# A change to a kernel

A Trainium2 kernel in Tile. Each change is traced through the code before it is run; then its result is given, and at the end why.

## The inputs

From the reference program:

~~~python
kernel_name = 'mk_adaln_ffn_d1_seqx_r2_fff9f0'
~~~

The reference program's inputs, by name, type and shape:

~~~text
x: float32 [4, 1024, 512]
cond_256: float32 [4, 128]
L0_cond_q_right: float32 [4, 128]
L0_cond_spectral_gate: float32 [1, 1, 1, 128]
L0_ffn_gate_w: float32 [8, 512]
L0_ffn_fc1_w: float32 [8, 2048, 512]
L0_ffn_fc1_b: float32 [8, 1, 2048]
L0_ffn_fc2_w: float32 [8, 2048, 512]
L0_ffn_fc2_b: float32 [8, 1, 512]
~~~

## The kernel

This version passes the check below. Parts that the changes do not touch are left out, as marked.

~~~python
from contextlib import ExitStack
import concourse.bass as bass
import concourse.tile as tile
from concourse import mybir
from concourse.ap import dram_disjoint_views
from concourse.masks import make_identity, make_upper_triangular
from concourse._compat import with_exitstack
F32 = mybir.dt.float32
BF16 = mybir.dt.bfloat16
F16 = mybir.dt.float16
I32 = mybir.dt.int32
AF = mybir.ActivationFunctionType
ALU = mybir.AluOpType
AX = mybir.AxisListType
PSUM = bass.MemoryType.PSUM
P = 128
D = 512
NJ = 4
E = 8
K = 2
H = 2048
N = 4096
NT = N // P
CAP = K * (N // E)
NS = E * CAP // P
HALF = 512
PER = HALF // P
NG = 4
HG = H // NG
HB = HG // 2
NHC = H // P
DB = D // 2
EPS = 1e-8
CW = 32
QT = P // CW
SIGN_L = ((1, -1, -1, -1), (1, 1, -1, 1), (1, 1, 1, -1), (1, -1, 1, 1))
SIGN_R = ((1, 1, 1, 1), (-1, 1, -1, 1), (-1, 1, 1, -1), (-1, -1, 1, 1))
@with_exitstack
def kernel_body(
    ctx: ExitStack,
    tc: tile.TileContext,
    x: bass.AP,
    xq: bass.AP,
    xt: bass.AP,
    small: bass.AP,
    b1: bass.AP,
    w1: bass.AP,
    w2: bass.AP,
    b2: bass.AP,
    out: bass.AP,
):
    nc = tc.nc
    V = nc.vector
    const = ctx.enter_context(tc.tile_pool(name="const", bufs=1))
    wpool = ctx.enter_context(tc.tile_pool(name="wpool", bufs=2))
    wsum = ctx.enter_context(tc.tile_pool(name="wsum", bufs=1))
    dram = ctx.enter_context(tc.tile_pool(name="dram", bufs=1, space=bass.MemoryType.DRAM))
    choice = dram.tile([N, 4], F32, name="choice")
    q_sb = const.tile([P, 33 + NJ * E], F32, name="q_sb")
    gw_sb = q_sb[:, 33:].rearrange("p (i e) -> p i e", e=E)
    b1_sb = const.tile([P, E, NHC], F32, name="b1_sb")
    nc.sync.dma_start(q_sb, small)
    nc.scalar.dma_start(b1_sb, b1)
    ident = const.tile([P, P], F32, name="ident")
    picked = const.tile([P, NT, 4], F32, name="picked")
    M = const.tile([P, NJ, NJ], F32, name="M")
    slot_tok = const.tile([P, NS], I32, name="slot_tok")
    slot_add = const.tile([P, NS], I32, name="slot_add")
    slot_cho = const.tile([P, NS], I32, name="slot_cho")
    quarter = const.tile([P, NS, QT], I32, name="quarter")
    def load_w1(k):
        e, g = divmod(k, NG)
        w = wpool.tile([P, 2, 2, 2, HB], F32, tag="w1", name=f"w1_{k}")
        nc.sync.dma_start(w, w1[e, g])
        return w
    def load_w2(k):
        e, g = divmod(k, NG)
        w = wpool.tile([P, 2, 2, D], F32, tag="w2", name=f"w2_{k}")
        nc.sync.dma_start(
            w, w2[e, g * HG : (g + 1) * HG, :].rearrange("(a c p) d -> p a c d", p=P, c=2)
        )
        return w
    def sums(pool, tag, k, shape, b11, b12, b21, b22, minus=False):
        t = [pool.tile(shape, F32, tag=f"{tag}{i}", name=f"{tag}{i}_{k}") for i in range(4)]
        G = nc.gpsimd
        steps = [
            lambda: G.tensor_tensor(t[0], b12, b11, ALU.subtract),
            lambda: G.tensor_tensor(t[1], b22, t[0], ALU.subtract),
            lambda: G.tensor_tensor(t[2], *((b12, b22) if minus else (b22, b12)), ALU.subtract),
            lambda: G.tensor_tensor(t[3], b21, t[1], ALU.subtract),
        ]
        return [b11, b21, b22, t[3], t[0], t[1], t[2]], steps
    def left1(k, w):
        s = [wsum.tile([P, 2, HB], F32, tag=f"s{i}", name=f"s{i}_{k}") for i in range(4)]
        G = nc.gpsimd
        steps = [
            lambda: G.tensor_tensor(s[0], w[:, 1, 0], w[:, 1, 1], ALU.add),
            lambda: G.tensor_tensor(s[1], s[0], w[:, 0, 0], ALU.subtract),
            lambda: G.tensor_tensor(s[2], w[:, 0, 0], w[:, 1, 0], ALU.subtract),
            lambda: G.tensor_tensor(s[3], w[:, 0, 1], s[1], ALU.subtract),
        ]
        return [w[:, 0, 0], w[:, 0, 1], s[3], w[:, 1, 1], s[0], s[1], s[2]], steps
    HS = HALF // 2
    def left_sub(k, n, block):
        G = nc.gpsimd
        t = wsum.tile([P, 4, P], F32, tag=f"sub{n}", name=f"sub{n}_{k}")
        def b(m, c):
            return block[:, c, m * P : (m + 1) * P]
        steps = [
            lambda: G.tensor_tensor(t[:, 0], b(1, 0), b(1, 1), ALU.add),
            lambda: G.tensor_tensor(t[:, 1], t[:, 0], b(0, 0), ALU.subtract),
            lambda: G.tensor_tensor(t[:, 2], b(0, 0), b(1, 0), ALU.subtract),
            lambda: G.tensor_tensor(t[:, 3], b(0, 1), t[:, 1], ALU.subtract),
        ]
        return [b(0, 0), b(0, 1), t[:, 3], b(1, 1), t[:, 0], t[:, 1], t[:, 2]], steps
    def right_sub(pool, e, n, block):
        t = pool.tile([P, 4, HS], F32, tag=f"xsub{n}", name=f"xsub{n}_{e}")
        def b(c, h):
            return block[:, c, h * HS : (h + 1) * HS]
        steps = [
            lambda: V.tensor_tensor(t[:, 0], b(0, 1), b(0, 0), ALU.subtract),
            lambda: V.tensor_tensor(t[:, 1], b(1, 1), t[:, 0], ALU.subtract),
            lambda: V.tensor_tensor(t[:, 2], b(1, 1), b(0, 1), ALU.subtract),
            lambda: V.tensor_tensor(t[:, 3], b(1, 0), t[:, 1], ALU.subtract),
        ]
        return [b(0, 0), b(1, 0), b(1, 1), t[:, 3], t[:, 0], t[:, 1], t[:, 2]], steps
    def right2(k, w):
        return sums(
            wsum,
            "t",
            k,
            [P, 2, DB],
            w[:, 0, :, :DB],
            w[:, 0, :, DB:],
            w[:, 1, :, :DB],
            w[:, 1, :, DB:],
            minus=True,
        )
    KE = K * E
    TG = 16
    GROUPS = NT // TG
    TC = 8
    BIG = 1.5 * 2.0**23
    PT = CAP // P
    WIDE = 40.0
    with ExitStack() as rctx:
        rctx.enter_context(tc.manual_schedule())
        rp = rctx.enter_context(tc.tile_pool(name="rp", bufs=1))
        xp = rctx.enter_context(tc.tile_pool(name="xp", bufs=GROUPS * NJ))
        gp = rctx.enter_context(tc.tile_pool(name="gp", bufs=2))
        oh = rctx.enter_context(tc.tile_pool(name="oh", bufs=2))
        rps = rctx.enter_context(tc.tile_pool(name="rps", bufs=2, space=PSUM))
        tps = rctx.enter_context(tc.tile_pool(name="tps", bufs=1, space=PSUM))
        def bank(pool, tag, n=""):
            return pool.tile([P, 512], F32, tag=tag, name=f"{tag}{n}")
        xb = {}
        for g in range(GROUPS):
            for j in range(NJ):
                xb[g, j] = xp.tile([P, QT, TG * CW], F32, tag="xb", name=f"xb{g}_{j}")
                nc.sync.dma_start(xb[g, j], xt[g, j])
        w1_next, w2_next = load_w1(0), load_w2(0)
        sign = rp.tile([P, 2, NJ, NJ], F32, name="sign")
# ... lines 163 to 168 left out
        eps = rp.tile([P, 1], F32, name="eps")
        V.memset(eps, EPS)
        PK = 2
        Gw = rp.tile([P, PK, NJ, CW], F32, name="Gw")
        V.memset(Gw, 0.0)
        make_identity(nc, ident)
        upper = rp.tile([P, P], BF16, name="upper")
        make_upper_triangular(nc, upper, 1.0, diag=False)
        ones = rp.tile([P, P], BF16, name="ones")
        nc.gpsimd.memset(ones, 1.0)
        def iota(shape, pattern, base, mult, name):
            i = rp.tile(shape, I32, name=name + "_i")
            nc.gpsimd.iota(i, pattern=pattern, base=base, channel_multiplier=mult)
            return i
        MID = N // 2
        TILES = [P, E, PT]
# ... lines 185 to 196 left out
        SUM = 4
        PAD = TG - SUM
        cnt = [
            [rp.tile([P, PAD + TG + 1, KE], BF16, name=f"cnt{g}_{i}") for i in range(3)]
# ... lines 201 to 206 left out
        ss = rp.tile([P, 2], F32, name="ss")
        sq = rp.tile([P, 2, NJ], F32, name="sq")
        for s in range(2):
            nc.scalar.activation(sq[:, s], q4[:, s, 0, :], AF.Square, accum_out=ss[:, s : s + 1])
        rt = rp.tile([P, 2], F32, name="rt")
        nc.scalar.activation(rt, ss, AF.Sqrt, bias=eps)
        LR = rp.tile([P, 2, NJ, NJ], F32, name="LR")
        V.tensor_tensor(LR, q4, sign, ALU.mult)
        CUBE = [P, NJ, NJ, NJ]
        prod = rp.tile(CUBE, F32, name="prod")
        V.tensor_tensor(
            prod,
            LR[:, 0].unsqueeze(2).to_broadcast(CUBE),
            LR[:, 1].rearrange("p k j -> p j k").unsqueeze(1).to_broadcast(CUBE),
            ALU.mult,
        )
        V.tensor_reduce(M, prod, AX.X, ALU.add)
        GC = [P, NJ, E, NJ]
        gprod = rp.tile(GC, F32, name="gprod")
        V.tensor_tensor(
            gprod,
            M.rearrange("p i j -> p j i").unsqueeze(2).to_broadcast(GC),
            gw_sb.rearrange("p i e -> p e i").unsqueeze(1).to_broadcast(GC),
            ALU.mult,
        )
        G = rp.tile([P, NJ, E], F32, name="G")
        V.tensor_reduce(G, gprod, AX.X, ALU.add)
        rr = rp.tile([P, 2], F32, name="rr")
        V.reciprocal(rr, rt)
        rt2 = rp.tile([P, 2], F32, name="rt2")
# ... lines 237 to 239 left out
        norm = rp.tile([P, 1], F32, name="norm")
# ... lines 241 to 244 left out
        rev = rp.tile([P, E], F32, name="rev")
        V.tensor_copy(rev, rev_i)
        mid = (P - 1) / 2
        lane = rp.tile([P, P, TC, K], F16, name="lane")
        tile_no = rp.tile([P, E, PT, TC, K], F16, name="tile_no")
        for k in range(K):
            lane_f = rp.tile([P, P], F32, name=f"lane_f{k}")
            V.tensor_copy(lane_f, lane_i[k])
            V.tensor_scalar(
                lane[:, :, :, k],
                lane_f.unsqueeze(2).to_broadcast([P, P, TC]),
                -mid,
                None,
                ALU.add,
            )
            tile_f = rp.tile(TILES, F32, name=f"tile_f{k}")
            V.tensor_copy(tile_f, tile_i[k])
            V.tensor_copy(
                tile_no[:, :, :, :, k].rearrange("p e s t -> p (e s) t"),
                tile_f.rearrange("p e s -> p (e s)").unsqueeze(2).to_broadcast([P, NS, TC]),
            )
        tile_no = tile_no.rearrange("p e s t k -> p (e s) (t k)")
        lane = lane.rearrange("p a t k -> p a (t k)")
        tok_f = rp.tile([P, NT], F32, name="tok_f")
        V.tensor_copy(tok_f, tok_i)
        tok_no = rp.tile([P, NT, K], F16, name="tok_no")
        V.tensor_copy(tok_no, tok_f.unsqueeze(2).to_broadcast([P, NT, K]))
        place = rp.tile([P, PT], F32, name="place")
        V.tensor_copy(place, place_i)
        spread = rp.tile([P, QT, QT, CW], F32, name="spread")
        V.tensor_copy(
            spread,
            ident.rearrange("p (q w) -> p q w", w=CW).unsqueeze(2).to_broadcast([P, QT, QT, CW]),
        )
        base = rp.tile([P, 1], F32, name="base")
        for c in range(QT):
            V.memset(base[c * CW : (c + 1) * CW], float(c * N))
        T8 = [P, TG, E]
        revb = rev.unsqueeze(1).to_broadcast(T8)
        lg = {}
        second = rp.tile([P, NT], F32, name="second")
        rank_first = rp.tile([P, NT, K], F32, name="rank_first")
        tok_ps = bank(tps, "tok_ps")[:, : K * NS].rearrange("p (k s) -> p k s", k=K)
        BK = TG // PK
        lt_ps = [bank(rps, "lt", g)[:, : BK * CW] for g in range(GROUPS)]
        def logits(g, js):
            for j in js:
                for s in range(PK):
                    for c in range(QT):
                        nc.tensor.matmul(
                            lt_ps[g][c * CW : (c + 1) * CW],
                            lhsT=Gw[:, s, j, :],
                            rhs=xb[g, j][:, c, s * BK * CW : (s + 1) * BK * CW],
                            start=j == 0 and s == 0,
                            stop=j == NJ - 1 and s == PK - 1,
                            tile_position=(0, c * CW),
                            skip_group_check=True,
                        )
        def turned(g):
            t = gp.tile([P, BK, CW], F32, tag="lt", name=f"lts{g}")
            V.transpose(t.rearrange("p t w -> p (t w)"), lt_ps[g])
            lg[g] = t[:, :, : PK * E].rearrange("p b (s e) -> p s b e", s=PK)
        def choose(g):
            ts = slice(g * TG, (g + 1) * TG)
            mask = cnt[g][0][:, PAD : PAD + TG].rearrange("p t (k e) -> p t k e", k=K)
            def over_e(a):
                return a.unsqueeze(2).to_broadcast(T8)
            mx = gp.tile([P, TG], F32, tag="mx", name=f"mx{g}")
            V.tensor_reduce(mx.rearrange("p (s b) -> p s b", s=PK), lg[g], AX.X, ALU.max)
            d = gp.tile(T8, F32, tag="d", name=f"d{g}")
            V.tensor_tensor(
                d.rearrange("p (s b) e -> p s b e", s=PK),
                lg[g],
                mx.rearrange("p (s b) -> p s b", s=PK)
                .unsqueeze(3)
                .to_broadcast([P, PK, BK, E]),
                ALU.subtract,
            )
            ex = gp.tile(T8, F32, tag="ex", name=f"ex{g}")
            nc.scalar.activation(ex, d, AF.Exp)
            q = gp.tile(T8, F32, tag="q", name=f"q{g}")
            V.scalar_tensor_tensor(q, d, 0.0, revb, ALU.is_equal, ALU.mult)
            for k in range(K):
# ... lines 328 to 330 left out
                if k == 0:
                    V.scalar_tensor_tensor(ex, mask[:, :, 0, :], -2.0, ex, ALU.mult, ALU.add)
                    V.tensor_reduce(second[:, ts], ex, AX.X, ALU.max)
                    q = gp.tile(T8, F32, tag="q", name=f"q1{g}")
# ... lines 335 to 347 left out
        rank_ps = {}
        def rank(g):
            flat = bank(rps, "rank", g)[:, : TG * KE]
            rank_ps[g] = flat.rearrange("p (t c) -> p t c", c=KE)
# ... lines 352 to 361 left out
        def places(g):
            each = [P, TG, K]
            r = gp.tile([P, TG, KE], F32, tag="r", name=f"r{g}")
# ... lines 365 to 367 left out
            loc = gp.tile(each, F32, tag="loc", name=f"loc{g}")
            V.tensor_reduce(loc, r.rearrange("p t (k e) -> p t k e", k=K), AX.X, ALU.add)
            h = gp.tile(each, F32, tag="h", name=f"h{g}")
            V.tensor_scalar(h, loc, 1.0 / P, BIG, ALU.mult, ALU.add)
            V.tensor_scalar(h, h, BIG, None, ALU.subtract)
            lo = gp.tile(each, F16, tag="lo", name=f"lo{g}")
            hi = gp.tile(each, F16, tag="hi", name=f"hi{g}")
# ... lines 375 to 379 left out
        A, W = {}, {}
        def one_hots(g, c, hi, lo, parts=1, by_tile=True):
# ... lines 382 to 386 left out
            B = oh.tile(of_tile, F16, tag="B", name=f"B{g}_{c}")
            W[g, c] = oh.tile(of_tile, F16, tag="W", name=f"W{g}_{c}")
            A[g, c] = oh.tile([P, P, TC * K], F16, tag="A", name=f"A{g}_{c}")
# ... lines 390 to 408 left out
        def tokens(g, c):
            for t in range(TC):
                for k in range(K):
                    nc.tensor.matmul(
                        tok_ps[:, k, :],
                        lhsT=A[g, c][:, :, t * K + k],
                        rhs=W[g, c][:, :, t * K + k],
                        start=g == 0 and c == 0 and t == 0 and k == 0,
                        stop=g == GROUPS - 1 and c == TG // TC - 1 and t == TC - 1,
                        skip_group_check=True,
                    )
        last = GROUPS - 1
# ... lines 421 to 423 left out
        logits(last, range(NJ // 2))
        rank(0)
        logits(last, range(NJ // 2, NJ))
        at = places(0)
        one_hots(0, 0, *at)
        tokens(0, 0)
        turned(last)
        choose(last)
        tot_ps = bank(rps, "rank", NT)[:, :KE]
        for n in range(0, TG + 1, SUM):
            c = cnt[last][2][:, PAD + n]
            nc.tensor.matmul(tot_ps, lhsT=ones, rhs=c, start=n == 0, stop=n == TG)
        total = rp.tile([P, KE], F32, name="total")
        nc.scalar.copy(total, tot_ps)
        rank(last)
        one_hots(0, 1, *at)
        tokens(0, 1)
        SE = [P, E, PT]
        placed = place.unsqueeze(1).to_broadcast(SE)
        left = [rp.tile(SE, F32, name=f"left{k}") for k in range(K)]
        has = rp.tile([P, K, E, PT], F32, name="has")
        any_ = rp.tile(SE, F32, name="any")
        has0 = has[:, 0]
        def of_e(k):
            return total[:, k * E : (k + 1) * E].unsqueeze(2).to_broadcast(SE)
        Q = nc.gpsimd
        Q.tensor_tensor(left[0], of_e(0), placed, ALU.subtract)
        Q.tensor_scalar(has0, left[0], 0.5, None, ALU.is_ge)
        Q.tensor_scalar(has[:, 1], has0, -1.0, 1.0, ALU.mult, ALU.add)
        Q.tensor_tensor(left[1], of_e(1), placed, ALU.add)
        Q.tensor_scalar(left[1], left[1], CAP - 0.5, None, ALU.is_ge)
        Q.tensor_tensor(any_, has0, left[1], ALU.add)
        Q.tensor_scalar(any_, any_, 0.5, -float(N), ALU.is_ge, ALU.mult)
        at = places(last)
        one_hots(last, 0, *at, parts=2)
        tokens(last, 0)
        one_hots(last, 1, *at, parts=2, by_tile=False)
        tokens(last, 1)
        any_ = any_.rearrange("p e s -> p (e s)")
        tok = rp.tile([P, K, NS], F32, name="tok")
        V.tensor_tensor(tok, tok_ps, has.rearrange("p k e s -> p k (e s)"), ALU.mult)
        tokf = rp.tile([P, NS], F32, name="tokf")
        V.scalar_tensor_tensor(slot_tok, tok[:, 0], float(MID), tok[:, 1], ALU.add, ALU.add)
        V.scalar_tensor_tensor(tokf, tok[:, 0], float(MID), tok[:, 1], ALU.add, ALU.add)
        V.scalar_tensor_tensor(slot_add, any_, float(N), tokf, ALU.add, ALU.add)
        quarter_ps = bank(rps, "rank", NT + 1)[:, : QT * NS].rearrange("p (q s) -> p q s", q=QT)
        for c in range(QT):
            nc.tensor.matmul(
                quarter_ps[:, c],
                lhsT=spread[:, c].rearrange("p q w -> p (q w)"),
                rhs=tokf,
                start=True,
                stop=True,
            )
        den = rp.tile([P, NT], F32, name="den")
        V.tensor_scalar(den, second, 1.0, None, ALU.add)
        V.reciprocal(picked[:, :, 0], den)
        V.tensor_tensor(picked[:, :, 1], second, picked[:, :, 0], ALU.mult)
        V.tensor_copy(picked[:, :, 2:], rank_first)
        V.tensor_scalar(quarter.rearrange("p s q -> p q s"), quarter_ps, base, None, ALU.add)
        t = rp.tile([P, NS], F32, name="t")
        V.tensor_scalar(t, tokf, -(P - 1) / 2, 1.0 / P, ALU.add, ALU.mult)
        V.tensor_scalar(t, t, BIG, None, ALU.add)
        V.tensor_scalar(t, t, BIG, None, ALU.subtract)
        u = rp.tile([P, NS], F32, name="u")
        V.scalar_tensor_tensor(u, t, -float(P), tokf, ALU.mult, ALU.add)
        V.scalar_tensor_tensor(u, u, float(NT), t, ALU.mult, ALU.add)
        V.tensor_copy(slot_cho, u)
    hp = ctx.enter_context(tc.tile_pool(name="hp", bufs=1))
    vp = ctx.enter_context(tc.tile_pool(name="vp", bufs=3))
    xdp = ctx.enter_context(tc.tile_pool(name="xdp", bufs=2))
    xtp = ctx.enter_context(tc.tile_pool(name="xtp", bufs=1))
    xgp = ctx.enter_context(tc.tile_pool(name="xgp", bufs=1))
    op = ctx.enter_context(tc.tile_pool(name="op", bufs=1))
    ap = ctx.enter_context(tc.tile_pool(name="ap", bufs=1))
    sp = ctx.enter_context(tc.tile_pool(name="sp", bufs=2))
    ps_x = ctx.enter_context(tc.tile_pool(name="ps_x", bufs=1, space=PSUM))
    ps_1 = ctx.enter_context(tc.tile_pool(name="ps_1", bufs=4, space=PSUM))
    ps_2 = ctx.enter_context(tc.tile_pool(name="ps_2", bufs=3, space=PSUM))
    SLOTS = CAP // P
    LEFT, RIGHT = slice(0, DB), slice(DB, D)
    STORED = (0, 1, 4, 5, 2, 3, 6, 7)
    NK = E * NG
    LAG = 2
    slots_of = [xgp.tile([P, PER, D], F32, name=f"rows{half}") for half in range(2)]
    def gather(e, st, src, at):
        t = slots_of[at // PER][:, at % PER]
        s = e * SLOTS + st
        nc.gpsimd.indirect_dma_start(
            out=t,
            out_offset=None,
            in_=src,
            in_offset=bass.IndirectOffsetOnAxis(ap=slot_tok[:, s : s + 1], axis=0),
        )
        return t
    def bank1(name):
        return ps_1.tile([P, HALF], F32, tag="p1", name=name)
    beside = [hp.tile([P, 3, 2, HALF], F32, name=f"beside{i}") for i in range(2)]
    unused = [hp.tile([P, 2, HALF], F32, name=f"hidden{i}") for i in range(5)]
    stored, turned_of = {}, {}
    out_of = dram_disjoint_views(out, SLOTS)
    class Rows:
        def __init__(self, e):
            self.e = e
            self.c = sp.tile([P, SLOTS, 4], F32, tag="c", name=f"c_{e}")
            self.w = sp.tile([P, SLOTS], F32, tag="w", name=f"w_{e}")
            self.rows = [None] * SLOTS
        def gather_choice(self, st):
            s = self.e * SLOTS + st
            nc.gpsimd.indirect_dma_start(
                out=self.c[:, st, :],
                out_offset=None,
                in_=choice,
                in_offset=bass.IndirectOffsetOnAxis(ap=slot_cho[:, s : s + 1], axis=0),
            )
        def gather_rows(self, st):
            assert self.e == E - 1 or STORED.index(st) in turned_of[self.e + 1]
            self.rows[st] = gather(self.e, st, out, STORED.index(st))
        def weights(self):
            mine = sp.tile([P, SLOTS, K], F32, tag="mine", name=f"mine_{self.e}")
            V.tensor_scalar(mine, self.c[:, :, K:], float(E - self.e), None, ALU.is_equal)
            V.tensor_tensor(mine, mine, self.c[:, :, :K], ALU.mult)
            V.tensor_reduce(self.w, mine, AX.X, ALU.add)
        def weigh(self, st, acc, columns=slice(0, D)):
            r = self.rows[st][:, columns]
            V.scalar_tensor_tensor(r, acc, self.w[:, st : st + 1], r, ALU.mult, ALU.add)
        def scatter(self, st):
            s = self.e * SLOTS + st
            stored.setdefault(self.e, set()).add(st)
            nc.gpsimd.indirect_dma_start(
                out=out_of[st],
                out_offset=bass.IndirectOffsetOnAxis(ap=slot_add[:, s : s + 1], axis=0),
                in_=self.rows[st],
                in_offset=None,
                bounds_check=N - 1,
                oob_is_err=False,
            )
        def store(self, st, acc):
            self.weigh(st, acc)
            self.scatter(st)
    class Slots:
        def __init__(self, e):
            self.e = e
            self.a = xdp.tile([P, NJ, HALF], F32, tag="xa", name=f"xa_{e}")
            self.c = xtp.tile([P, 2, HALF], F32, tag="xc", name=f"xc_{e}")
            self.b = xdp.tile([P, 2, HALF], F32, tag="xb", name=f"xb_{e}")
            self.rotated = 0
        def gather(self, half):
            for st in range(half * PER, (half + 1) * PER):
                gather(self.e, st, x, st)
        def gather_quarters(self, half, st, q):
            if q == 0:
                assert self.e == 1 or STORED[half * PER + st] in stored[self.e - 2]
            s = self.e * SLOTS + half * PER + st
            nc.gpsimd.indirect_dma_start(
                out=slots_of[half][:, st, q * P : (q + 1) * P],
                out_offset=None,
                in_=xq,
                in_offset=bass.IndirectOffsetOnAxis(ap=quarter[:, s, q : q + 1], axis=0),
            )
        def quarters(self, half):
            return [
                lambda st=st, q=q: self.gather_quarters(half, st, q)
                for st in range(PER)
                for q in range(QT)
            ]
        def turn_squares(self, half, j, t):
            V.transpose(
                t.rearrange("p (a w) -> p a w", w=CW),
                slots_of[half].rearrange("p s (q j w) -> p j (s q) w", q=QT, j=NJ)[:, j],
            )
            if j == NJ - 1:
                for st in range(PER):
                    turned_of.setdefault(self.e, set()).add(half * PER + st)
        def steps(self, half):
            bank = {}
            def squares(j):
                bank[j] = self.bank(half, j, ps_x, "xps")
                self.turn_squares(half, j, bank[j])
            for j in range(NJ):
                yield lambda j=j: squares(j)
                if j == 0:
                    yield lambda: [self.add(half, i, 0, bank[0]) for i in range(2)]
                    yield lambda: [self.add(half, i, 0, bank[0]) for i in range(2, NJ)]
                    continue
                for i in range(NJ):
                    yield lambda i=i, j=j: self.add(half, i, j, bank[j])
        def of(self, half, i):
            return self.a[:, i] if half == 0 else (self.c[:, i] if i < 2 else self.b[:, i - 2])
        def bank(self, half, j, pool, tag):
            return pool.tile([P, HALF], F32, tag=tag, name=f"xps_{self.e}_{half}_{j}")
        def transpose(self, half, j, st, t):
            nc.tensor.transpose(
                t[:, st * P : (st + 1) * P], slots_of[half][:, st, j * P : (j + 1) * P], ident
            )
        def add(self, half, i, j, t):
            self.rotated += i == NJ - 1
            self.weighted(self.of(half, i), i, j, t)
        def weighted(self, to, i, j, t):
            if j == 0:
                nc.scalar.activation(to, t, AF.Copy, scale=M[:, i, 0:1])
            else:
                V.scalar_tensor_tensor(to, t, M[:, i, j : j + 1], to, ALU.mult, ALU.add)
        def factors(self):
            return sums(
                xtp,
                "x",
                self.e,
                [P, 2, HALF],
                self.a[:, :2],
                self.c,
                self.a[:, 2:],
                self.b,
            )
    now = [0, 0]
    background = []
    fetches = []
    def turn(n=1):
        for _ in range(n):
            if background:
                background.pop(0)()
        if fetches:
            fetches.pop(0)()
    def product2(out, st0, factors, n, first, tiles=range(2)):
        for m in tiles:
            for c in range(2):
                nc.tensor.matmul(
                    out[m] if isinstance(out, list) else out[:, m],
                    lhsT=factors[0][n][:, c, (st0 + m) * P : (st0 + m + 1) * P],
# ... lines 653 to 663 left out
        def last():
            hidden[k][2] = s4 = unused.pop(0)
            V.tensor_tensor(s4, h21, s2, ALU.subtract)
# ... lines 667 to 673 left out
    def relu(h):
        nc.scalar.activation(h, h, AF.Relu)
    def within(out, subs, n, i, first=False):
        nc.tensor.matmul(
            out,
            lhsT=subs[0][n][i],
            rhs=subs[1][n][i],
            start=first,
            stop=True,
            skip_group_check=True,
        )
    def layer1(k, factors, subs):
# ... lines 686 to 689 left out
        A, B = slice(0, HS), slice(HS, HALF)
        a = [bank1(f"a{m}_{k}") for m in range(2)]
        def half(out, m, n, first):
            for c in range(2):
                nc.tensor.matmul(
                    out,
                    lhsT=factors[0][n][:, c, m * P : (m + 1) * P],
                    rhs=factors[1][n][:, c, :],
                    start=first and c == 0,
                    stop=c == 1,
                    skip_group_check=True,
                )
# ... lines 702 to 705 left out
        for m in range(2):
# ... lines 707 to 710 left out
            yield
        def pair(n, o, at, base, base_read):
            two = h[:, at : at + 2]
            t, u = bank1(f"t{n}_{k}"), bank1(f"u{n}_{k}")
            halves = t.rearrange("p (n s) -> p n s", n=2)
            def both(bank, i, first=False):
                within(bank[:, A], subs, n, i, first)
                within(bank[:, B], subs, o, i)
            def add(m, half):
                to = two[:, :, m, half]
                V.tensor_tensor(to, halves, to, ALU.add)
# ... lines 722 to 743 left out
        def from5(m):
            nc.scalar.activation(h21[:, m], a[m], AF.Identity, bias=hi[:, m : m + 1])
        def from4(m):
            V.tensor_tensor(r12[:, m], b[m], r12[:, m], ALU.add)
# ... lines 748 to 761 left out
    PAIRS = (slice(0, 2 * P), slice(2 * P, 4 * P))
    def layer1_plain(k, w, x):
        e, g = divmod(k, NG)
        lo, hi = (b1_sb[:, e, g * 4 + 2 * a : g * 4 + 2 * a + 2] for a in range(2))
        h11, h21, r12 = (beside[k % 2][:, i] for i in range(3))
        h22 = unused.pop(0)
        for half in range(2):
            to = ((h11, lo, AF.Relu), (h21, hi, AF.Relu)) if half == 0 else (
                (h22, hi, AF.Relu), (r12, lo, AF.Identity))
            blocks = (0, 1) if half == 0 else (1, 0)
            ps = [[bank1(f"p{half}{n}{m}_{k}") for m in range(2)] for n in range(2)]
            read = None
            parts = PAIRS if half == 0 else (slice(0, HALF),)
            for at, i in ((at, i) for at in parts for i in range(NJ)):
                done = i == NJ - 1 and at.stop == HALF
                for n, block in enumerate(blocks):
                    for m in range(2):
                        nc.tensor.matmul(
                            ps[n][m][:, at],
                            lhsT=w[:, block, i // 2, i % 2, m * P : (m + 1) * P],
                            rhs=x.of(half, i)[:, at],
                            start=i == 0 and at.start == 0,
                            stop=i == NJ - 1,
                            skip_group_check=True,
                        )
                        if read:
                            read()
                            read = None
                        if done:
                            h, bias, func = to[n]
                            read = lambda h=h[:, m], ps=ps[n][m], func=func, b=bias[:, m : m + 1]: (
                                nc.scalar.activation(h, ps, func, bias=b)
                            )
                if done:
                    read()
                if half == 1 and done:
                    chain(k, h22)
                if len(parts) == 1 or i % 2:
                    yield
    def first_layers():
        xs = Slots(0)
# ... lines 803 to 805 left out
        def banks(half):
            return [xs.bank(half, j, *((ps_x, "xps") if j == 3 else (ps_2, "p2"))) for j in range(NJ)]
        def rotated(half):
            t = banks(half)
            for st in range(PER):
                for j in range(NJ):
                    xs.transpose(half, j, st, t[j])
            for i in range(NJ):
                for j in range(NJ):
                    xs.add(half, i, j, t[j])
        def rotated_by_pairs():
            t = banks(0)
            for st in range(PER):
                for j in range(NJ):
                    at = (j % 2 * 2 + st % 2) * P
                    nc.tensor.transpose(
                        t[st // 2 * 2 + j // 2][:, at : at + P],
                        slots_of[0][:, st, j * P : (j + 1) * P],
                        ident,
                    )
            for n, slots in enumerate(PAIRS):
                for i in range(NJ):
                    for j in range(NJ):
                        at = j % 2 * 2 * P
                        xs.weighted(
                            xs.of(0, i)[:, slots], i, j, t[n * 2 + j // 2][:, at : at + 2 * P]
                        )
        rotated_by_pairs()
        xf, fill = xs.factors()
        left_f, w1_t, w2_t = None, None, None
        w1_of = {}
        lefts, right_subs = {}, {}
        TURN_OF_SUM = {8: 2, 9: 0, 10: 1, 13: 3}
        nxt = None
        for k in range(NK):
            e, g = divmod(k, NG)
            if k + 1 < NK:
                w1_t, w2_t = load_w1(k + 1), load_w2(k + 1)
                w1_of[k + 1] = w1_t
                left_n, steps = left1(k + 1, w1_t)
                loaded[k + 1] = w2_t
            else:
                left_n, steps = None, []
            if g == 0 and e + 1 < E:
                nxt = Slots(e + 1)
            fill_n = []
            if g == NG - 1 and e + 1 < E:
                xf_n, fill_n = nxt.factors()
            if k == 0:
                rights[0], more = right2(0, w2_next)
                lefts[1], first_sub = left_sub(1, 1, w1_t[:, 0, 1])
                lefts[6], second_sub = left_sub(1, 6, left_n[6])
                for f in [*more, *steps, *first_sub, *second_sub]:
                    f()
            ahead = {i: [] for i in range(14)}
            def later(steps, turns):
                for f, i in zip(steps, turns):
                    ahead[i].append(f)
            if k:
                for n, block, turns in (
                    (2, left_f[2], (2, 3, 4, 5)),
                    (3, w1_of[k][:, 1, 1], (6, 7, 8, 9)),
                ):
                    lefts[n], more = left_sub(k, n, block)
                    later(more, turns)
                if k == 1 or g == 0:
                    for n, turns in ((6, (1, 2, 2, 3)), (2, (4, 4, 5, 5)), (3, (6, 7, 8, 9))):
                        right_subs[n], more = right_sub(xtp, e, n, xf[n])
                        later(more, turns)
                if k == 1:
                    right_subs[1], more = right_sub(xtp, e, 1, xf[1])
                    later(more, (0, 0, 1, 1))
                units = layer1(k, (left_f, xf), (dict(lefts), right_subs))
            else:
                units = layer1_plain(k, w1_next, xs)
            for i, _ in enumerate(units):
                now[:] = k, i
                if k:
                    if i == 8 and k + 1 < NK:
                        lefts[6], more = left_sub(k + 1, 6, left_n[6])
                        later(more, (9, 10, 11, 12))
                        lefts[1], more = left_sub(k + 1, 1, w1_of[k + 1][:, 0, 1])
                        later(more, (10, 11, 12, 13))
                        if g == NG - 1:
                            right_subs[1], more = right_sub(xtp, e + 1, 1, xf_n[1])
                            later(more, (8, 9, 9, 12))
                    for f in ahead[i]:
                        f()
                if k == 0 and i == 2:
                    rotated(1)
                    for f in fill:
                        f()
                if k == 0 and i == 1:
                    nc.scalar.dma_start(choice.rearrange("(p t) c -> p t c", p=P), picked)
                    nc.scalar.dma_start(*(a.rearrange("(b r) d -> r b d", r=PT) for a in (out, x)))
                if e + 1 < E:
                    if (g, i) in ((0, 12 if e else 5), (1, 12)):
                        fetches.extend(nxt.quarters(g))
                    if (g, i) in ((1, 11), (2, 9)):
                        background.extend(nxt.steps(g - 1))
                if k and left_n and i in TURN_OF_SUM:
                    steps[TURN_OF_SUM[i]]()
                if k and fill_n and i >= 10:
                    assert nxt.rotated == 2 * NJ
                    fill_n.pop(0)()
                yield
            left_f = left_n
            if g == NG - 1 and e + 1 < E:
                xf = xf_n
    loaded = {}
    rights = {}
    biases = {}
    def load_b2(e):
        b2_sb = op.tile([P, D], F32, tag="b2", name=f"b2_{e}")
        nc.gpsimd.dma_start(b2_sb, b2[e : e + 1, :].to_broadcast([P, D]))
        biases[e] = b2_sb.unsqueeze(1).to_broadcast([P, 4, D])
    def second_layers():
        accs, rows = {}, {}
        def start(k, st0):
            e, g = divmod(k, NG)
            before = biases[e] if g == 0 else accs[st0]
            a = ps_2.tile([P, 2, DB], F32, tag="p2", name=f"a2_{k}_{st0}")
            v1 = vp.tile([P, 2, DB], F32, tag="v", name=f"v1_{k}_{st0}")
            product2(a, st0, (hidden[k], rights[k]), 0, True)
            V.tensor_tensor(v1, a, before[:, :2, :DB], ALU.add)
            return a, v1
        units = [(k, st0) for k in range(NK) for st0 in range(0, PER, 2)]
        a, v1 = start(0, 0)
        yield
        for n, (k, st0) in enumerate(units):
            e, g = divmod(k, NG)
            if g == 0:
                before = biases[e]
                acc = accs[st0] = ap.tile([P, 4, D], F32, tag=f"acc{st0}", name=f"acc{st0}_{e}")
            else:
                before = acc = accs[st0]
            factors = (hidden[k], rights[k])
            if g == 2 and st0 == 0:
                r = rows[e] = Rows(e)
                fetches.extend(lambda st=st, r=r: r.gather_choice(st) for st in range(SLOTS))
            if g == NG - 1 and st0 == 0:
                background.append(rows[e].weights)
                fetches.extend(lambda st=st, r=rows[e]: r.gather_rows(st) for st in STORED)
                if e + 1 < E:
                    fetches.append(lambda e=e: load_b2(e + 1))
            top, low = slice(0, 2), slice(2, 4)
            o11, o12 = acc[:, top, :DB], acc[:, top, DB:]
            o21, o22 = acc[:, low, :DB], acc[:, low, DB:]
            i12, i21, i22 = before[:, top, DB:], before[:, low, :DB], before[:, low, DB:]
            b = ps_2.tile([P, 2, DB], F32, tag="p2", name=f"b2_{k}_{st0}")
            product2(b, st0, factors, 1, True)
            V.tensor_tensor(o11, b, v1, ALU.add)
            yield
            v2 = vp.tile([P, 2, DB], F32, tag="v", name=f"v2_{k}_{st0}")
            product2(a, st0, factors, 5, False)
            V.tensor_tensor(v2, a, i12, ALU.add)
            yield
            tiles = STORED[2 * st0 : 2 * st0 + 4]
            last = n + 1 == len(units)
            if last:
# ... lines 966 to 972 left out
                b = [
                    ps_2.tile([P, HALF], F32, tag="p2", name="b_top")[:, :DB],
                    ps_x.tile([P, HALF], F32, tag="xps", name="b_low")[:, :DB],
# ... lines 976 to 978 left out
            v3 = vp.tile([P, 2, DB], F32, tag="v", name=f"v3_{k}_{st0}")
# ... lines 980 to 990 left out
            if last:
# ... lines 992 to 997 left out
                for m in range(2):
                    product2(b, st0, factors, 2, False, (m,))
                    r.weigh(tiles[m], b[m], RIGHT)
                    r.scatter(tiles[m])
                return
            product2(a, st0, factors, 3, False)
            V.tensor_tensor(o21, a, i21, ALU.add)
            if last_of_group and k + 1 < NK:
                for f in more[:3]:
                    f()
            yield
            product2(b, st0, factors, 2, False)
            V.tensor_tensor(o12, b, v2, ALU.add)
            if last_of_group and k + 1 < NK:
                more[3]()
            if g == NG - 1:
                for i, st in enumerate(tiles):
                    background.append(
                        lambda st=st, r=rows[e], a=acc[:, i, :]: r.store(st, a)
                    )
            yield
            if n + 1 < len(units):
                a, v1 = ahead
    PACE = (
# ... lines 1022 to 1026 left out
    with tc.manual_schedule():
        first, second = first_layers(), second_layers()
        for _ in range(2 * NJ + LAG):
            next(first)
            turn()
        going = True
        while going:
            going = False
            for n, gen in enumerate((first, second)):
                if next(gen, "end") == "end":
                    continue
                going = True
                k, i = now
                turn(1 if k in (0, NK - 1) else PACE[0 if k == 1 else min(k % NG, 2)][i][n])
        while background:
            turn()
def kernel(**inputs):
    import numpy as np
    import concourse.bacc as bacc
    from concourse.bass_utils import run_bass_kernel_spmd
    a = {k: np.asarray(v) for k, v in inputs.items()}
    x = np.ascontiguousarray(a["x"]).reshape(N, D)
    cross = [i ^ k for i in range(NJ) for k in range(NJ)]
    small = np.concatenate(
        [
            a["cond_256"].T[:, cross],
            a["L0_cond_q_right"].T[:, cross],
            a["L0_cond_spectral_gate"].reshape(1, P).T,
            a["L0_ffn_gate_w"].reshape(E, NJ, P).transpose(2, 1, 0).reshape(P, NJ * E),
        ],
        axis=1,
    )
    laid = {
        "x": x,
        "xq": x.reshape(N, NJ, 4, 32).transpose(2, 0, 1, 3).reshape(4 * N, P),
        "xt": x.reshape(2, 16, 4, 32, NJ, P).transpose(0, 4, 5, 2, 1, 3),
        "small": small,
        "b1": a["L0_ffn_fc1_b"].reshape(E, NHC, P).transpose(2, 0, 1),
        "w1": a["L0_ffn_fc1_w"].reshape(E, NG, 2, HB, 2, 2, P).transpose(0, 1, 6, 2, 4, 5, 3),
        "w2": a["L0_ffn_fc2_w"],
        "b2": a["L0_ffn_fc2_b"].reshape(E, D),
    }
    nc = bacc.Bacc("TRN2", target_bir_lowering=False, num_devices=1)
    arrays, args = {}, []
    for name, v in laid.items():
        v = np.ascontiguousarray(v)
        arrays[f"in_{name}_dram"] = v
        args.append(
            nc.dram_tensor(
                f"in_{name}_dram", v.shape, mybir.dt.from_np(v.dtype), kind="ExternalInput"
            ).ap()
        )
    args.append(nc.dram_tensor("out_0_dram", (N, D), F32, kind="ExternalOutput").ap())
    with tile.TileContext(nc) as tc:
        kernel_body(tc, *args)
    r = run_bass_kernel_spmd(nc, [arrays], core_ids=[0])
    return r.results[0]["out_0_dram"].reshape(4, 1024, D)
~~~

## The check

Each version is built for the chip and then run in the instruction-level simulator with its race detector on. The run must end, and the outputs must be finite and agree with the reference within bounds. A version can fail by a data race, a semaphore race, a deadlock, NaN or inf, wrong values, a read of memory that it has not written, or a refusal by the build. The simulator fills memory that was never written with NaN and refuses most reads of bytes that still belong to an earlier tile. Tile gives a tile its slot at its first write; tiles of one tag take their slots in the order in which the code first writes them, while other ready work may be reordered; a deadlock over slots is found when the kernel is built. The race detector takes semaphore waits and drains, with what follows from them, as order. Queue order serves between TensorE's matmuls and transposes, except in the row-tile case below; on another engine it does not order a compute instruction's write after an earlier compute instruction's read, whatever the distance. It also counts as data races, when nothing orders them, two engines on one PSUM bank and 32-partition quadrant, reads included; two matmuls from different row tiles of one tiling mode into one bank and quadrant; and two Pool instructions in which different Q7 cores both read or both write the same 16 partitions, the cores being counted from each operand's start partition. A wait on an engine's compute instruction covers its earlier compute instructions. Most reads of SBUF or PSUM bytes last written under another tensor's name are refused, padding included.

## Change 1, to the kernel above

~~~diff
--- before.py
+++ after.py
@@ -67,7 +67,6 @@
     slot_tok = const.tile([P, NS], I32, name="slot_tok")
     slot_add = const.tile([P, NS], I32, name="slot_add")
     slot_cho = const.tile([P, NS], I32, name="slot_cho")
-    quarter = const.tile([P, NS, QT], I32, name="quarter")
     def load_w1(k):
         e, g = divmod(k, NG)
         w = wpool.tile([P, 2, 2, 2, HB], F32, tag="w1", name=f"w1_{k}")
@@ -271,14 +270,6 @@
         V.tensor_copy(tok_no, tok_f.unsqueeze(2).to_broadcast([P, NT, K]))
         place = rp.tile([P, PT], F32, name="place")
         V.tensor_copy(place, place_i)
-        spread = rp.tile([P, QT, QT, CW], F32, name="spread")
-        V.tensor_copy(
-            spread,
-            ident.rearrange("p (q w) -> p q w", w=CW).unsqueeze(2).to_broadcast([P, QT, QT, CW]),
-        )
-        base = rp.tile([P, 1], F32, name="base")
-        for c in range(QT):
-            V.memset(base[c * CW : (c + 1) * CW], float(c * N))
         T8 = [P, TG, E]
         revb = rev.unsqueeze(1).to_broadcast(T8)
         lg = {}
@@ -466,21 +457,11 @@
         V.scalar_tensor_tensor(slot_tok, tok[:, 0], float(MID), tok[:, 1], ALU.add, ALU.add)
         V.scalar_tensor_tensor(tokf, tok[:, 0], float(MID), tok[:, 1], ALU.add, ALU.add)
         V.scalar_tensor_tensor(slot_add, any_, float(N), tokf, ALU.add, ALU.add)
-        quarter_ps = bank(rps, "rank", NT + 1)[:, : QT * NS].rearrange("p (q s) -> p q s", q=QT)
-        for c in range(QT):
-            nc.tensor.matmul(
-                quarter_ps[:, c],
-                lhsT=spread[:, c].rearrange("p q w -> p (q w)"),
-                rhs=tokf,
-                start=True,
-                stop=True,
-            )
         den = rp.tile([P, NT], F32, name="den")
         V.tensor_scalar(den, second, 1.0, None, ALU.add)
         V.reciprocal(picked[:, :, 0], den)
         V.tensor_tensor(picked[:, :, 1], second, picked[:, :, 0], ALU.mult)
         V.tensor_copy(picked[:, :, 2:], rank_first)
-        V.tensor_scalar(quarter.rearrange("p s q -> p q s"), quarter_ps, base, None, ALU.add)
         t = rp.tile([P, NS], F32, name="t")
         V.tensor_scalar(t, tokf, -(P - 1) / 2, 1.0 / P, ALU.add, ALU.mult)
         V.tensor_scalar(t, t, BIG, None, ALU.add)
@@ -571,22 +552,35 @@
         def gather(self, half):
             for st in range(half * PER, (half + 1) * PER):
                 gather(self.e, st, x, st)
-        def gather_quarters(self, half, st, q):
-            if q == 0:
-                assert self.e == 1 or STORED[half * PER + st] in stored[self.e - 2]
+        def gather_ahead(self, t, half, st):
             s = self.e * SLOTS + half * PER + st
             nc.gpsimd.indirect_dma_start(
-                out=slots_of[half][:, st, q * P : (q + 1) * P],
+                out=t,
                 out_offset=None,
                 in_=xq,
-                in_offset=bass.IndirectOffsetOnAxis(ap=quarter[:, s, q : q + 1], axis=0),
-            )
-        def quarters(self, half):
-            return [
-                lambda st=st, q=q: self.gather_quarters(half, st, q)
-                for st in range(PER)
-                for q in range(QT)
-            ]
+                in_offset=bass.IndirectOffsetOnAxis(ap=slot_tok[:, s : s + 1], axis=0),
+            )
+        def exchange(self, t, half, at, b):
+            assert self.e == 1 or all(
+                STORED[half * PER + st] in stored[self.e - 2] for st in range(at, at + t.shape[1])
+            )
+            for q in range(QT):
+                nc.sync.dma_start(
+                    slots_of[half][
+                        q * CW : (q + 1) * CW, at : at + t.shape[1], b * P : (b + 1) * P
+                    ],
+                    t[b * CW : (b + 1) * CW, :, q * P : (q + 1) * P],
+                )
+        def arrivals(self, half):
+            n = PER if half == 0 else 2
+            t = self.a if half == 0 else self.b
+            for at in range(0, PER, n):
+                for st in range(n):
+                    yield lambda st=st, at=at: self.gather_ahead(t[:, st], half, at + st)
+                yield from [lambda: None] * 2
+                for b in range(QT):
+                    yield lambda b=b, at=at: self.exchange(t, half, at, b)
+                yield from [lambda: None] * 2
         def turn_squares(self, half, j, t):
             V.transpose(
                 t.rearrange("p (a w) -> p a w", w=CW),
@@ -832,7 +826,7 @@
                         )
         rotated_by_pairs()
         xf, fill = xs.factors()
-        left_f, w1_t, w2_t = None, None, None
+        left_f, w1_t = None, None
         w1_of = {}
         lefts, right_subs = {}, {}
         TURN_OF_SUM = {8: 2, 9: 0, 10: 1, 13: 3}
@@ -840,10 +834,11 @@
         for k in range(NK):
             e, g = divmod(k, NG)
             if k + 1 < NK:
-                w1_t, w2_t = load_w1(k + 1), load_w2(k + 1)
+                w1_t = load_w1(k + 1)
+                if k == 0:
+                    loaded[1] = load_w2(1)
                 w1_of[k + 1] = w1_t
                 left_n, steps = left1(k + 1, w1_t)
-                loaded[k + 1] = w2_t
             else:
                 left_n, steps = None, []
             if g == 0 and e + 1 < E:
@@ -880,6 +875,8 @@
                 units = layer1_plain(k, w1_next, xs)
             for i, _ in enumerate(units):
                 now[:] = k, i
+                if k > 1 and i == 3:
+                    loaded[k] = load_w2(k)
                 if k:
                     if i == 8 and k + 1 < NK:
                         lefts[6], more = left_sub(k + 1, 6, left_n[6])
@@ -899,8 +896,8 @@
                     nc.scalar.dma_start(choice.rearrange("(p t) c -> p t c", p=P), picked)
                     nc.scalar.dma_start(*(a.rearrange("(b r) d -> r b d", r=PT) for a in (out, x)))
                 if e + 1 < E:
-                    if (g, i) in ((0, 12 if e else 5), (1, 12)):
-                        fetches.extend(nxt.quarters(g))
+                    if (g, i) in ((0, 12 if e else 5), (1, 8)):
+                        fetches.extend(nxt.arrivals(g))
                     if (g, i) in ((1, 11), (2, 9)):
                         background.extend(nxt.steps(g - 1))
                 if k and left_n and i in TURN_OF_SUM:
@@ -1058,7 +1055,7 @@
     )
     laid = {
         "x": x,
-        "xq": x.reshape(N, NJ, 4, 32).transpose(2, 0, 1, 3).reshape(4 * N, P),
+        "xq": x.reshape(N, NJ, 4, 32).transpose(0, 2, 1, 3).reshape(N, D),
         "xt": x.reshape(2, 16, 4, 32, NJ, P).transpose(0, 4, 5, 2, 1, 3),
         "small": small,
         "b1": a["L0_ffn_fc1_b"].reshape(E, NHC, P).transpose(2, 0, 1),
~~~

### Trace

1. The diff, in order.
- `quarter` (const, I32) goes.
- `spread` and `base` go from `rp`.
- The `rps` tile "rank" number NT+1, its four matmuls and the VectorE write of `quarter` go.
- `gather_quarters` and `quarters` become `gather_ahead` (Pool indirect DMA into `self.a` or `self.b`), `exchange` (four sync DMAs, SBUF to `slots_of`) and `arrivals`.
- `load_w2(k+1)` at the head of k becomes `load_w2(1)` at k=0, and `load_w2(k)` at i==3 for k>1. This touches tag w2, two slots.
- The second fetch start moves from (1,12) to (1,8).
- `xq` becomes [N, D], transposed (0,2,1,3).

2. Removed names. Is `quarter`, `spread` or `base` still read? `quarter` had one reader, `gather_quarters`, which is gone. `base` in `pair` is a parameter. `ident` is still written by `make_identity` and read by the transposes. Removing the last rank tile only drops its own PE write and VectorE read; `tok_ps`, `tokf` and `slot_tok` keep their producers. Some lines of `first_layers` are left out, so a stray `w2_t` there cannot be excluded, but the printed loop has none left.

3. Does the new layout give the same bytes? The old `spread[:, c]` is ident[p, c*32+w] repeated over q', so quarter[q'*32+w, s, c] = tok[c*32+w] + q'*N. The old xq row b*N+n holds x[n, j*128+b*32+v] at column j*32+v. The old result is therefore slots[q'*32+w, st, c*128+j*32+v] = x[tok[c*32+w], j*128+q'*32+v].
The new xq row n holds x[n, j*128+b*32+v] at column b*128+j*32+v. The exchange copies `t[b*CW.., :, q*P..]` to partitions q*32.. and columns b*128... That gives slots[q*32+w, st, b*128+j*32+v] = x[tok[b*32+w], j*128+q*32+v]. With c=b and q'=q the two are identical.

4. Shapes. `self.a` is [P,4,512], so `t[:, st]` is [P,512], matching D. `self.b` is [P,2,512], with n=2 and at = 0, 2. For half 1, at=2, st=1: s = e*8+4+3, the last slot. Exchange source and destination are both [32, n, 128], where `t.shape[1]` is 4 or 2. Partition movement is in dim 0 on each side, so the DMA rule about later dims stepping partitions does not bite. Each run is 512 bytes. Sixteen partition × block pairs (q, b) cover 128×512 of each slot, so no byte of `slots_of` is stale.

5. Late binding. The lambdas bind st, at and b as defaults; t and half are constant within one generator. `fetches.extend` drains the generator at once, and each half has its own call. Counts: half 0 gives 4+2+4+2 = 12, half 1 gives 2×(2+2+4+2) = 20.

6. Timeline. `layer1_plain` yields 4+4 = 8 times. `layer1` seems to yield 14 times (`ahead` has 14 keys; the body is partly left out). Two fetches go per unit.
- Middle e: half 0 starts at (0,12); 4 items go by (0,13), 8 more by (1,3). The squares of half 0 are pushed at (1,11), so the exchange is traced before that read.
- Half 1 starts at (1,8): 12 items by (1,13), 8 more by (2,3). Its squares are pushed at (2,9).
- e=0: it starts at (0,5) with one turn per unit during the lead. 5 items are gone by (1,1), the rest by about (1,5). `rotated(1)` read `slots_of[1]` at i=2 of k=0, earlier still.
- Last: with e=7 there is no `nxt`, so no fetch of this kind.

7. Does staging in `self.a` collide with a live tile? `xdp` has bufs=2, so Slots(e+1).a takes the slot of Slots(e-1).a. That tile's last readers are the layer-1 matmuls and `right_sub` of expert e-1, finished in code before 4e. The first write moves earlier, to (0,12), still after them. `self.b` is alike. `self.a` is overwritten by `add` from (1,11), after its exchanges, which are gone by (1,3) or, for e=0, by about (1,5); `self.b` by `add` after (2,9). The second round of gathers into `self.b` follows the first round's exchanges, and Tile tracks that write-after-read with a DMA completion wait. Nothing rests on queue order here.

8. Are `slots_of` rows still in use when exchanged? Expert e-2's rows are scattered from them; Tile orders the sync write after the scatter if it is traced later, which the `assert` demands. Half 0 needs STORED[0..3] = 0,1,4,5, the tiles of st0=0. If `second_layers` yields 14 times per k after the start yield, those four stores enter `background` near (0,9). The first exchange is item 6, at (1,1). About 12 turns lie between, for 4 pops. The old code needed the first by (0,12) and the fourth only by about (1,4). `PACE` is left out, so a run of zeros cannot be excluded, but four pops in twelve turns is modest.
Half 1: stores of 2,3,6,7 enter near (1,2). The first exchange is item 4, at (1,10), and the second pair at (2,1). `steps` joins the `background` list only at (1,11), behind the stores.

9. Is `loaded[k]` set before `rights` needs it? The lead is 10 first-layer steps, so second-layer call m follows first position (1, 2+m). Code for second k opens at about (k+1,3), and `load_w2(k+1)` runs at (k+1,3) before the second generator's turn. The use for k+1 hangs on `last_of_group`, later by half a k. k=1 is loaded at k=0 and k=2 at (2,3); for k=31, position (31,3) exists.

10. Deadlock on the sync queue. `load_w2(k)` needs the slot of w2_{k-2}. The last reads are factor 2 of second k-2, at m=14 of that k, which falls at (k,2), one position before the load. For k=2, call m=14 follows (2,2). The wait thus points backward. Formerly the load stood ahead of its slot's last readers; leaving it so would have put the exchanges behind a long wait. Loads of w1 wait on layer 1 of k-1, also backward. An exchange waits on a Pool gather, which stands behind Pool sums fed by w1 loads issued before it on sync. No edge returns to the exchange, since its only consumer is the squares turned later.

11. Races. The four exchange DMAs of one call write disjoint partitions, and different b write disjoint columns. VectorE's transpose reads all of them and needs several DMA completions, which Tile waits for. No PSUM bank or Pool compute is added. SBUF shrinks slightly. `slot_tok` is I32 and written by VectorE before the main part; the first layer's gathers use it the same way.

12. Weighing. The index algebra, shapes and slot reuse close on printed lines; the queue order rests on the 14-yield count, partly in left-out lines. The riskiest access is the exchange of half 0 at (1,1) into `slots_of`, which demands four stores at once. It is guarded by the `assert` on `stored[self.e - 2]` and closed for memory order by Tile's tracking; only the unseen `PACE` could trip it. A pass is forecast.

Verdict before the run: it passes the check (chance of passing: 84 in 100).

### Result

The version passed the check.

## Why change 1 passed

A near version deadlocked:

~~~text
DeadlockException: Deadlock detected!
Tile w2_2_802 (needed by I-803, InstDMACopy from kernel.py::78) is waiting for a slot of tag 'w2' of pool 'wpool' (bufs=2); all of that tag's slots are held by w2_0_115, w2_1_653.
Tile s3_2_807 (needed by I-1039, InstTensorTensor from kernel.py::99) is waiting for a slot of tag 's3' of pool 'wsum' (bufs=1); all of that tag's slots are held by s3_1_658.
If the tiles on a line above must be live at the same time, raise bufs= for their tag or give some of them another tag.
  line 1074, in kernel: with tile.TileContext(nc) as tc:
~~~

From that version to this one:

~~~diff
--- before.py
+++ after.py
@@ -827,5 +827,5 @@
         rotated_by_pairs()
         xf, fill = xs.factors()
-        left_f, w1_t, w2_t = None, None, None
+        left_f, w1_t = None, None
         w1_of = {}
         lefts, right_subs = {}, {}
@@ -835,8 +835,9 @@
             e, g = divmod(k, NG)
             if k + 1 < NK:
-                w1_t, w2_t = load_w1(k + 1), load_w2(k + 1)
+                w1_t = load_w1(k + 1)
+                if k == 0:
+                    loaded[1] = load_w2(1)
                 w1_of[k + 1] = w1_t
                 left_n, steps = left1(k + 1, w1_t)
-                loaded[k + 1] = w2_t
             else:
                 left_n, steps = None, []
@@ -875,4 +876,6 @@
             for i, _ in enumerate(units):
                 now[:] = k, i
+                if k > 1 and i == 3:
+                    loaded[k] = load_w2(k)
                 if k:
                     if i == 8 and k + 1 < NK:
~~~

It holds because the exchanges on the sync queue never stand behind a `w2` load whose slot is still needed. `load_w2(k)` now stands at `k > 1 and i == 3`. By the trace's 14-yield count, second layer k-2 makes its last read of that slot at (k,2), one position earlier. The exchanges of half 0 are issued at (1,1) and (1,2), or from (1,2) to (1,4) while e is 0, when no `w2` load stands at (1,3). The last of half 1 are issued at (2,1) and (2,2). For later experts, those of half 1 at (1,10) and (1,11) stand behind the load at (1,3), whose slot's last readers are already in the queues.

The near version called `load_w2(k + 1)` at the head of k. Its message shows `w2_2` waiting while `w2_0` and `w2_1` hold both slots. The likely cycle, since the message prints only two waits:
- The exchanges for `nxt` stand on sync behind the load of `w2_2`.
- `turn_squares`, queued from (1,11), waits on VectorE for the exchanges.
- VectorE adds of second layer 0 stand behind it, so TensorE stalls and `w2_0` is never freed.

`s3_2` waiting on `s3_1` fits the same stall, with layer 1 of k=1 unfinished.

The deciding rule comes from the code and the message: with two `w2` slots and sync order kept by `tc.manual_schedule()`, a slot wait blocks everything behind it.

On a chip. No chip run of this version is shown, and a pass in the simulator leaves that open.

The trace in hindsight. Step 10 decided it: the load now follows its slot's last readers.

Step 10 has one false statement and one reason that does not carry its conclusion.
- "would have put the exchanges behind a long wait": the near version's run shows a deadlock, because the wait never ends.
- "No edge returns to the exchange, since its only consumer is the squares": the conclusion holds for this version, but not for that reason. The squares stand on VectorE ahead of second-layer adds, and through those adds an edge can return to a `w2` load. The placement at `i == 3` cuts it.

The counts of 12 and 20 items, and positions (1,1), (1,10), (2,1) and (k,2), recount correctly. The last rests on 14 yields per k, partly in left-out lines. Step 8 rested on the unseen `PACE`; the pass settles that its `assert` holds.

To carry over. When DMAs that compute waits on are moved to a queue that also carries prefetches under a kept order, check that each prefetch ahead of them waits only for slot readers that do not themselves stand behind that compute on any engine.
